# A change to a kernel

A Trainium2 kernel in raw Bass. Each change is traced through the code before it is run; then its result is given, and at the end why.

## The kernel

This version passes the check below. Parts that the changes do not touch are left out, as marked.

~~~python
import concourse.bass as bass
from concourse import mybir
from contextlib import ExitStack
class Stage:
    def __init__(self, sem, per):
        self.sem, self.per = sem, per
    def at(self, b, k):
        return b * self.per + (k + 1)
def mamba_moe_retention(nc: bass.Bass, x, w_bf, w_dt, vec_bf, w_f, vec_f, ffn_bias, w1, w2, out):
    fp32 = mybir.dt.float32
    bf16 = mybir.dt.bfloat16
    i32 = mybir.dt.int32
    ALU = mybir.AluOpType
    ACT = mybir.ActivationFunctionType
    AX = mybir.AxisListType
    P = 128
    B, L, M = x.shape
    T = L // P
    C = 512
    H = L // C
    TC = C // P
    ND = 2
    N = 16
    TAPS = 4
    PAD = TAPS - 1
    R = w_dt.shape[0]
    E, _, F = w1.shape
    NF = F // P
    CAP = B * L // E
    S = H * N
    EPS = 1e-5
    FAR = 65536.0
    x_v = x.rearrange("b (t p) m -> b p t m", p=P)
    out_v = out.rearrange("b (h t p) m -> b h p t m", p=P, h=H)
    slot_x = nc.dram_tensor("slot_x", (E * CAP, M), fp32, kind="Internal").ap()
    slot_y = nc.dram_tensor("slot_y", (E * CAP, M), fp32, kind="Internal").ap()
    x1_d = nc.dram_tensor("x1_d", (B, P, T * M), fp32, kind="Internal").ap()
    slot_d = nc.dram_tensor("slot_d", (B, P, T), i32, kind="Internal").ap()
    gate_d = nc.dram_tensor("gate_d", (B, P, T), fp32, kind="Internal").ap()
    ctx = ExitStack()
    with ctx:
        def sb(name, shape, dt=fp32):
            return ctx.enter_context(nc.sbuf_tensor(name, shape, dt))
        def sem(name):
            return ctx.enter_context(nc.semaphore(name))
        stages = {}
        def stage(engine, name, per):
            s = Stage(sem(name), per)
            stages.setdefault(engine, []).append(s)
            return s
# ... lines 51 to 65 left out
        wq, wv, wo, wg_, wffT, aux1, aux2 = [wf[:, i * M:(i + 1) * M] for i in range(7)]
        w_gate = wf[:, 7 * M:7 * M + E]
        vecf = sb("vecf", [P, 3])
        lam, ln_g, ln_b = [vecf[:, i:i + 1] for i in range(3)]
        ffb = sb("ffb", [P, M])
        ffp = sb("ffp", [P, M])
        ffm = sb("ffm", [P, M])
        lam_row = sb("lam_row", [P, C])
        ident = sb("ident", [P, P])
        identb = sb("identb", [P, P], bf16)
        onesf = sb("onesf", [P, P])
# ... lines 77 to 85 left out
        X = sb("X", [P, T, M])
        st = sb("st", [P, T, 6])
        mv = sb("mv", [P, T, 2])
        ve = sb("ve", [P, T])
        rstd = sb("rstd", [P, T])
# ... lines 91 to 98 left out
        dtu = sb("dtu", [P, ND, L])
        sp_a = sb("sp_a", [P, ND, C])
        sp_l = sb("sp_l", [P, ND, C])
# ... lines 102 to 109 left out
        x1 = sb("x1", [P, T, M])
        xn1 = sb("xn1", [P, T, M])
# ... lines 112 to 115 left out
        r_sm = sb("r_sm", [P, T])
        gate = sb("gate", [P, T])
# ... lines 118 to 125 left out
        slot_f = sb("slot_f", [P, T])
        slot = sb("slot", [P, T], i32)
# ... lines 128 to 133 left out
        g_x1 = X
        g_y = x1
        x2 = xn1
        xn2T = xn1T
        state = dbu[:, 0, :, :]
        ret = dbu[:, 1, :, :]
        sgate = hs[:, 0, :, :]
        retn = hs[:, 1, :, :]
        retT = hc[:, 0, :, :]
        y4 = hc[:, 1, :, :]
        x3 = sb("x3", [P, T, M])
        xn = sb("xn", [P, T, M])
        xn3T = sp_a
        ffs = sp_l
        fft = sp_r
        res = dtu[:, :, 0:C]
        slot2 = sb("slot2", [P, T], i32)
        gate2 = sb("gate2", [P, T])
        st2 = sb("st2", [P, T, 6])
        mv2 = sb("mv2", [P, T, 2])
        ve2 = sb("ve2", [P, T])
        rstd2 = sb("rstd2", [P, T])
        bank = [ctx.enter_context(nc.psum_tensor(f"bank{i}", [P, C], fp32)) for i in range(8)]
# ... lines 157 to 161 left out
        x1_out, route_out, scattered = sem("x1_out"), sem("route_out"), sem("scattered")
# ... lines 163 to 166 left out
        l2_in, gathered, out_done = sem("l2_in"), sem("gathered"), sem("out_done")
        dve_fence, pool_fence, sp_fence = sem("dve_fence"), sem("pool_fence"), sem("sp_fence")
        c_pool, c_dve, c_act, c_pe, g_zero = sem("c_pool"), sem("c_dve"), sem("c_act"), sem("c_pe"), sem("g_zero")
# ... lines 170 to 184 left out
        x1d, stat1, aggr1, nrm1 = [stage("dve", n, k) for n, k in
                                   (("x1d", H), ("stat1", T), ("aggr1", T), ("nrm1", T))]
        eps2, rs2 = stage("pool", "eps2", 1), stage("pool", "rs2", 1)
        te1, exd = stage("act", "te1", H), stage("act", "exd", 1)
        route = stage("dve", "route", 18)
        etr, eup, edn = [stage("pe", n, k) for n, k in (("etr", 2), ("eup", 2 * NF), ("edn", 2))]
        ete, erl, eod = stage("dve", "ete", 2), stage("act", "erl", 2 * NF), stage("dve", "eod", 2)
        x2d, stat2, aggr2, nrm2, yst, yag, ynr = [
            stage("dve", n, T) for n in ("x2d", "stat2", "aggr2", "nrm2", "yst", "yag", "ynr")]
        stat3, aggr3, nrm3 = [stage("dve", n, T) for n in ("stat3", "aggr3", "nrm3")]
        retd, stated, y4d, x3d, ffd, resd = [
            stage("dve", n, H) for n in ("retd", "stated", "y4d", "x3d", "ffd", "resd")]
        eps3, rs3, eps4, rs4, eps5, rs5 = [
            stage("pool", n, H) for n in ("eps3", "rs3", "eps4", "rs4", "eps5", "rs5")]
        tr2, qvg, trY, trN, oP, tr3, ffP = [
            stage("pe", n, H) for n in ("tr2", "qvg", "trY", "trN", "oP", "tr3", "ffP")]
        te2, sgd, aff, te3, fft_d = [stage("act", n, H) for n in ("te2", "sgd", "aff", "te3", "fft_d")]
        N_POOL, N_DVE = 13, 1 + 1 + ND * TAPS + 5
        block = ctx.enter_context(nc.Block())
        def credit(eng, engine):
            for s in stages[engine]:
                eng.sem_inc(s.sem, 1)
        def wait(eng, s, b, k):
            eng.wait_ge(s.sem, s.at(b, k))
        def fence(eng, own):
            eng.sem_inc(own, 1)
        @block.sync
        def _(sp):
            sp.dma_start(vbf[:, :], vec_bf).then_inc(vbf_in, 16)
            sp.dma_start(wbf[:, :], w_bf).then_inc(wbf_in, 16)
            sp.dma_start(wdt[:, :], w_dt).then_inc(wdt_in, 16)
            with sp.Fori(0, B) as b:
                wait(sp, x1d, b, 0)
                fence(sp, sp_fence)
                sp.dma_start(X[:, :, :], x_v[bass.ds(b, 1)].squeeze(0)).then_inc(x_in, 16)
                sp.wait_ge(x_in, b * 16 + 16)
                fence(sp, sp_fence)
                wait(sp, x1d, b, H)
                fence(sp, sp_fence)
                sp.dma_start(x1_d[bass.ds(b, 1)].squeeze(0), x1[:, :, :].rearrange("p t m -> p (t m)")).then_inc(x1_out, 16)
                wait(sp, route, b, 18)
                fence(sp, sp_fence)
                sp.dma_start(slot_d[bass.ds(b, 1)].squeeze(0), slot[:, :]).then_inc(route_out, 16)
                sp.dma_start(gate_d[bass.ds(b, 1)].squeeze(0), gate[:, :]).then_inc(route_out, 16)
                sp.wait_ge(x1_out, b * 16 + 16)
                fence(sp, sp_fence)
                sp.wait_ge(route_out, b * 32 + 32)
                fence(sp, sp_fence)
            sp.wait_ge(scattered, 16 * B * T)
            with sp.Fori(0, E // 2) as e:
                for k in range(2):
                    wait(sp, eup, e, NF * k)
                    fence(sp, sp_fence)
                    sp.dma_start(ew1[:, k, :], w1[bass.ds(2 * e + k, 1)].squeeze(0)).then_inc(w1_in[k], 16)
                    wait(sp, etr, e, k)
                    fence(sp, sp_fence)
                    sp.dma_start(ex[:, k, :].rearrange("p (t m) -> p t m", t=TC),
                                 slot_x[bass.ds((2 * e + k) * CAP, CAP), :].rearrange("(t p) m -> p t m", p=P)).then_inc(ex_in[k], 16)
                    wait(sp, edn, e, k)
                    fence(sp, sp_fence)
                    sp.dma_start(ew2[:, k, :].rearrange("p (f m) -> p f m", f=NF),
                                 w2[bass.ds(2 * e + k, 1)].squeeze(0).rearrange("(f p) m -> p f m", p=P)).then_inc(w2_in[k], 16)
                for k in range(2):
                    wait(sp, eod, e, k + 1)
                    fence(sp, sp_fence)
                    sp.dma_start(slot_y[bass.ds((2 * e + k) * CAP, CAP), :].rearrange("(t p) m -> p t m", p=P),
                                 eo[:, k, :].rearrange("p (t m) -> p t m", t=TC)).then_inc(eo_out[k], 16)
                for k in range(2):
                    sp.wait_ge(eo_out[k], e * 16 + 16)
                    fence(sp, sp_fence)
            with sp.Fori(0, B) as b:
                wait(sp, x2d, b, 0)
                fence(sp, sp_fence)
                sp.dma_start(g_x1[:, :, :].rearrange("p t m -> p (t m)"), x1_d[bass.ds(b, 1)].squeeze(0)).then_inc(l2_in, 16)
                sp.dma_start(slot2[:, :], slot_d[bass.ds(b, 1)].squeeze(0)).then_inc(l2_in, 16)
                sp.dma_start(gate2[:, :], gate_d[bass.ds(b, 1)].squeeze(0)).then_inc(l2_in, 16)
                sp.wait_ge(l2_in, b * 48 + 48)
                fence(sp, sp_fence)
                for h in range(H):
                    wait(sp, resd, b, h + 1)
                    fence(sp, sp_fence)
                    sp.dma_start(out_v[bass.ds(b, 1), h].squeeze(0), res[:, h, :].rearrange("p (t m) -> p t m", t=TC)).then_inc(out_done, 16)
                    sp.wait_ge(out_done, b * (16 * H) + 16 * (h + 1))
                    fence(sp, sp_fence)
            sp.wait_ge(out_done, 16 * B * H)
        @block.gpsimd
        def _(pool):
            credit(pool, "pool")
            pool.memset(identb[:, :], 0.0).then_inc(c_pool, 1)
            pool.memset(ident[:, :], 0.0).then_inc(c_pool, 1)
            pool.memset(sel[:, :, :], 0.0).then_inc(c_pool, 1)
            pool.memset(tri[:, :], 0.0).then_inc(c_pool, 1)
            pool.memset(half_neg[:, :], -0.5).then_inc(c_pool, 1)
# ... lines 278 to 293 left out
            def inv_sqrt(vin, vtmp, vout, s_var, k_var, s_eps, s_out, b, k, cols):
                wait(pool, s_var, b, k_var)
                fence(pool, pool_fence)
                pool.tensor_scalar(vtmp, vin, EPS, None, ALU.add).then_inc(s_eps.sem, 1)
                wait(pool, s_eps, b, k + 1)
                pool.tensor_tensor(vout, vtmp, half_neg[:, 0:cols], ALU.pow).then_inc(s_out.sem, 1)
            with pool.Fori(0, B) as b:
# ... lines 301 to 315 left out
                for t in range(T):
                    pool.indirect_dma_start(slot_x, bass.IndirectOffsetOnAxis(slot[:, t:t + 1], 0), xn1[:, t, :], None,
                                            bounds_check=E * CAP - 1, oob_is_err=False).then_inc(scattered, 16)
                pool.wait_ge(scattered, b * (16 * T) + 16 * T)
            for k in range(2):
                pool.wait_ge(eo_out[k], 16 * (E // 2))
            with pool.Fori(0, B) as b:
                wait(pool, x2d, b, 0)
                fence(pool, pool_fence)
                pool.memset(g_y[:, :, :], 0.0).then_inc(g_zero, 1)
                pool.wait_ge(g_zero, b + 1)
                pool.wait_ge(l2_in, b * 48 + 48)
                fence(pool, pool_fence)
                for t in range(T):
                    pool.indirect_dma_start(g_y[:, t, :], None, slot_y, bass.IndirectOffsetOnAxis(slot2[:, t:t + 1], 0),
                                            bounds_check=E * CAP - 1, oob_is_err=False).then_inc(gathered, 16)
                for h in range(H):
                    ts = slice(h * TC, (h + 1) * TC)
                    inv_sqrt(mv2[:, ts, 1], ve2[:, ts], rstd2[:, ts], aggr2, TC * (h + 1), eps3, rs3, b, h, TC)
                    inv_sqrt(mv2[:, ts, 1], ve2[:, ts], rstd2[:, ts], yag, TC * (h + 1), eps4, rs4, b, h, TC)
                    inv_sqrt(mv2[:, ts, 1], ve2[:, ts], rstd2[:, ts], aggr3, TC * (h + 1), eps5, rs5, b, h, TC)
        @block.scalar
        def _(act):
            credit(act, "act")
            act.dma_start(wf[:, :], w_f).then_inc(wf_in, 16)
            act.dma_start(vecf[:, :], vec_f).then_inc(vecf_in, 16)
            act.dma_start(ffb[:, :], ffn_bias).then_inc(ffb_in, 16)
            act.wait_ge(c_dve, 1)
            act.dma_start(slot_x.rearrange("(t p) m -> p t m", p=P),
# ... lines 345 to 398 left out
            with act.Fori(0, B) as b:
                for h in range(H):
                    cs = slice(h * C, (h + 1) * C)
                    wait(act, tr2, b, h + 1)
                    act.activation(xn2T[:, cs], bank[0][:, :], ACT.Copy).then_inc(te2.sem, 1)
                    wait(act, qvg, b, h + 1)
                    act.activation(sgate[:, h, :], bank[3][:, :], ACT.Silu).then_inc(sgd.sem, 1)
                    wait(act, trN, b, h + 1)
                    act.activation(retT[:, h, :], bank[5][:, :], ACT.Identity, bias=ln_b, scale=ln_g).then_inc(aff.sem, 1)
                    wait(act, tr3, b, h + 1)
                    act.activation(xn3T[:, h, :], bank[0][:, :], ACT.Copy).then_inc(te3.sem, 1)
                    wait(act, ffd, b, h + 1)
                    act.activation(fft[:, h, :], ffs[:, h, :], ACT.Tanh).then_inc(fft_d.sem, 1)
        @block.vector
        def _(dve):
            credit(dve, "dve")
            dve.memset(zrow[:, :], 0.0).then_inc(c_dve, 1)
            dve.wait_ge(vbf_in, 16)
            dve.tensor_copy(vf[:, :], vbf[:, :]).then_inc(c_dve, 1)
            dve.wait_ge(c_dve, 2)
            dve.wait_ge(c_pool, N_POOL)
# ... lines 420 to 428 left out
            def layer_norm(src, stv, mvv, rsv, dst, ks, s_st, s_ag, s_rs, rs_k, s_nr, b, k0):
                n = len(ks)
                for t in ks:
                    dve.bn_stats(stv[:, t, :], src(t)).then_inc(s_st.sem, 1)
                wait(dve, s_st, b, k0 + n)
                fence(dve, dve_fence)
                for t in ks:
                    dve.bn_aggr(mvv[:, t, :], stv[:, t, :]).then_inc(s_ag.sem, 1)
                wait(dve, s_ag, b, k0 + n)
                wait(dve, s_rs, b, rs_k)
                for t in ks:
                    dve.tensor_scalar(dst(t), src(t), mvv[:, t, 0:1], rsv[:, t:t + 1], ALU.subtract, ALU.mult).then_inc(s_nr.sem, 1)
            with dve.Fori(0, B) as b:
# ... lines 442 to 467 left out
                for s in range(S):
# ... lines 469 to 486 left out
                    if n == N - 1:
                        for d in range(ND):
# ... lines 489 to 494 left out
                            dve.tensor_tensor(yg[:, d, h * C:(h + 1) * C], y1[:, d, :], sz[:, d, h * C:(h + 1) * C],
                                              ALU.mult).then_inc(ygd.sem, 1)
                for h in range(H):
                    wait(dve, outp, b, h + 1)
                    dve.tensor_tensor(x1[:, h * TC:(h + 1) * TC, :], X[:, h * TC:(h + 1) * TC, :],
                                      bank[6 + h][:, :].rearrange("p (t m) -> p t m", t=TC), ALU.add).then_inc(x1d.sem, 1)
                wait(dve, x1d, b, H)
                layer_norm(lambda t: x1[:, t, :], st, mv, rstd, lambda t: xn1[:, t, :], range(T),
                           stat1, aggr1, rs2, 1, nrm1, b, 0)
                q = [0]
                def step(ins):
                    ins.then_inc(route.sem, 1)
                    q[0] += 1
                    wait(dve, route, b, q[0])
                def over_e(v):
                    return v.unsqueeze(2).to_broadcast([P, T, E])
# ... lines 511 to 521 left out
                step(dve.reciprocal(gate[:, :], r_sm[:, :]))
# ... lines 523 to 534 left out
                step(dve.tensor_tensor(loc[:, :, :], loc[:, :, :], mask[:, :, :], ALU.mult))
                dve.reduce_sum(slot_f[:, :], te(loc[:, :, :]), AX.X).then_inc(c_dve, 1)
                dve.wait_ge(c_dve, b + (N_DVE + 1))
                step(dve.tensor_copy(slot[:, :], slot_f[:, :]))
            with dve.Fori(0, E // 2) as e:
# ... lines 540 to 547 left out
            dve.tensor_scalar(lam_row[:, :], onesf[:, 0:1].to_broadcast([P, C]), lam, None, ALU.mult).then_inc(c_dve, 1)
            dve.wait_ge(c_pe, 1)
            dve.tensor_copy(ffp[:, :], bank[0][:, 0:M]).then_inc(c_dve, 1)
            dve.wait_ge(c_pe, 2)
            dve.tensor_copy(ffm[:, :], bank[1][:, 0:M]).then_inc(c_dve, 1)
            dve.wait_ge(c_dve, N_DVE + B + 3)
            with dve.Fori(0, B) as b:
                dve.wait_ge(gathered, b * (16 * T) + 16 * T)
                dve.wait_ge(l2_in, b * 48 + 48)
                for t in range(T):
                    dve.scalar_tensor_tensor(x2[:, t, :], g_y[:, t, :], gate2[:, t:t + 1], g_x1[:, t, :],
                                             ALU.mult, ALU.add).then_inc(x2d.sem, 1)
                wait(dve, x2d, b, T)
                for h in range(H):
                    ks = range(h * TC, (h + 1) * TC)
                    t4 = lambda v: v.rearrange("p (t m) -> p t m", t=TC)
                    layer_norm(lambda t: x2[:, t, :], st2, mv2, rstd2, lambda t: xn[:, t, :], ks,
                               stat2, aggr2, rs3, h + 1, nrm2, b, h * TC)
                    wait(dve, qvg, b, h + 1)
                    dve.tensor_tensor_scan(state[:, h, :], lam_row[:, :], bank[1][:, :],
                                           0.0 if h == 0 else state[:, h - 1, C - 1:C], ALU.mult, ALU.add).then_inc(stated.sem, 1)
                    wait(dve, stated, b, h + 1)
                    dve.tensor_tensor(ret[:, h, :], state[:, h, :], bank[2][:, :], ALU.mult).then_inc(retd.sem, 1)
                    wait(dve, trY, b, h + 1)
                    layer_norm(lambda t: bank[4][:, (t % TC) * M:(t % TC + 1) * M], st2, mv2, rstd2,
                               lambda t: retn[:, h, (t % TC) * M:(t % TC + 1) * M], ks,
                               yst, yag, rs4, h + 1, ynr, b, h * TC)
                    wait(dve, aff, b, h + 1)
                    wait(dve, sgd, b, h + 1)
                    dve.tensor_tensor(y4[:, h, :], retT[:, h, :], sgate[:, h, :], ALU.mult).then_inc(y4d.sem, 1)
                    wait(dve, oP, b, h + 1)
                    dve.tensor_tensor(x3[:, h * TC:(h + 1) * TC, :], x2[:, h * TC:(h + 1) * TC, :], t4(bank[6][:, :]), ALU.add).then_inc(x3d.sem, 1)
                    wait(dve, x3d, b, h + 1)
                    layer_norm(lambda t: x3[:, t, :], st2, mv2, rstd2, lambda t: xn[:, t, :], ks,
                               stat3, aggr3, rs5, h + 1, nrm3, b, h * TC)
                    wait(dve, ffP, b, h + 1)
                    dve.tensor_tensor(t4(ffs[:, h, :]), t4(bank[7][:, :]), ffb[:, :].unsqueeze(1).to_broadcast([P, TC, M]), ALU.add).then_inc(ffd.sem, 1)
                    wait(dve, fft_d, b, h + 1)
                    dve.tensor_tensor(t4(res[:, h, :]), x3[:, h * TC:(h + 1) * TC, :], t4(fft[:, h, :]), ALU.add).then_inc(resd.sem, 1)
        @block.tensor
        def _(pe):
            credit(pe, "pe")
            pe.wait_ge(c_pool, N_POOL)
            pe.wait_ge(wbf_in, 16)
            pe.wait_ge(wdt_in, 16)
# ... lines 593 to 631 left out
                def row(bk, j, h):
                    return pe.matmul(bank[bk][:, :], sel[:, j, :], bct[:, h * C:(h + 1) * C], start=True, stop=True)
# ... lines 634 to 695 left out
            wait(pe, eod, E // 2 - 1, 2)
            pe.matmul(bank[0][:, 0:M], aux1, wffT, start=True, stop=True).then_inc(c_pe, 1)
            pe.wait_ge(c_dve, N_DVE + B + 2)
            pe.matmul(bank[1][:, 0:M], ffp[:, :], aux2, start=True, stop=True).then_inc(c_pe, 1)
            pe.wait_ge(c_dve, N_DVE + B + 3)
            with pe.Fori(0, B) as b:
                for h in range(H):
                    cs = slice(h * C, (h + 1) * C)
                    wait(pe, nrm2, b, TC * (h + 1))
                    wait(pe, te3, b, h)
                    for t in range(TC):
                        last = pe.transpose(bank[0][:, t * P:(t + 1) * P], xn[:, h * TC + t, :], ident[:, :])
                    last.then_inc(tr2.sem, 1)
                    wait(pe, te2, b, h + 1)
                    wait(pe, retd, b, h)
                    pe.matmul(bank[1][:, :], wv, xn2T[:, cs], start=True, stop=True)
                    pe.matmul(bank[2][:, :], wq, xn2T[:, cs], start=True, stop=True)
                    wait(pe, sgd, b, h)
                    pe.matmul(bank[3][:, :], wg_, xn2T[:, cs], start=True, stop=True).then_inc(qvg.sem, 1)
                    wait(pe, retd, b, h + 1)
                    for t in range(TC):
                        last = pe.transpose(bank[4][:, t * P:(t + 1) * P], ret[:, h, t * P:(t + 1) * P], ident[:, :])
                    last.then_inc(trY.sem, 1)
                    wait(pe, ynr, b, TC * (h + 1))
                    for t in range(TC):
                        last = pe.transpose(bank[5][:, t * P:(t + 1) * P], retn[:, h, t * M:(t + 1) * M], ident[:, :])
                    last.then_inc(trN.sem, 1)
                    wait(pe, y4d, b, h + 1)
                    for t in range(TC):
                        last = pe.matmul(bank[6][:, t * M:(t + 1) * M], y4[:, h, t * P:(t + 1) * P], wo, start=True, stop=True)
                    last.then_inc(oP.sem, 1)
                    wait(pe, nrm3, b, TC * (h + 1))
                    for t in range(TC):
                        last = pe.transpose(bank[0][:, t * P:(t + 1) * P], xn[:, h * TC + t, :], ident[:, :])
                    last.then_inc(tr3.sem, 1)
                    wait(pe, te3, b, h + 1)
                    for t in range(TC):
                        last = pe.matmul(bank[7][:, t * M:(t + 1) * M], xn3T[:, h, t * P:(t + 1) * P], ffm[:, :], start=True, stop=True)
                    last.then_inc(ffP.sem, 1)
def kernel(**inputs):
# ... lines 736 to 740 left out
    P = 128
    def by_part(v):
        d = v.shape[0] // P
        return v.reshape(d, P, -1).transpose(1, 0, 2).reshape(P, -1)
    arrays = {
# ... lines 746 to 753 left out
        "ffn_bias": np.tile(a["L1_ffn_bias"][None, :], (P, 1)),
# ... lines 755 to 759 left out
    args = [nc.dram_tensor(k, v.shape, mb.dt.from_np(v.dtype), kind="ExternalInput").ap() for k, v in arrays.items()]
    out = nc.dram_tensor("out", a["L0_attn_x"].shape, mb.dt.float32, kind="ExternalOutput").ap()
# ... lines 762 to 764 left out
~~~

## The check

Each version is built for the chip and then run in the instruction-level simulator with its race detector on. The run must end, and the outputs must be finite and agree with the reference within bounds. A version can fail by a data race, a semaphore race, a deadlock, NaN or inf, wrong values, a read of memory that it has not written, or a refusal by the build. The simulator fills memory that was never written with NaN and refuses most reads of bytes that still belong to an earlier tile.

## Change 1, to the kernel above

~~~diff
--- before.py
+++ after.py
@@ -34,9 +34,6 @@
     out_v = out.rearrange("b (h t p) m -> b h p t m", p=P, h=H)
     slot_x = nc.dram_tensor("slot_x", (E * CAP, M), fp32, kind="Internal").ap()
     slot_y = nc.dram_tensor("slot_y", (E * CAP, M), fp32, kind="Internal").ap()
-    x1_d = nc.dram_tensor("x1_d", (B, P, T * M), fp32, kind="Internal").ap()
-    slot_d = nc.dram_tensor("slot_d", (B, P, T), i32, kind="Internal").ap()
-    gate_d = nc.dram_tensor("gate_d", (B, P, T), fp32, kind="Internal").ap()
     ctx = ExitStack()
     with ctx:
         def sb(name, shape, dt=fp32):
@@ -67,7 +64,7 @@
         w_gate = wf[:, 7 * M:7 * M + E]
         vecf = sb("vecf", [P, 3])
         lam, ln_g, ln_b = [vecf[:, i:i + 1] for i in range(3)]
-        ffb = sb("ffb", [P, M])
+        ffb = sb("ffb", [1, C])
         ffp = sb("ffp", [P, M])
         ffm = sb("ffm", [P, M])
         lam_row = sb("lam_row", [P, C])
@@ -107,14 +104,15 @@
         carry = sb("carry", [P, N, ND])
         y1 = sb("y1", [P, ND, C], bf16)
         yg = sb("yg", [P, ND, L], bf16)
-        x1 = sb("x1", [P, T, M])
+        xa = sb("xa", [P, B * T, M])
+        slot_all = sb("slot_all", [P, B * T], i32)
+        gate_all = sb("gate_all", [P, B * T])
         xn1 = sb("xn1", [P, T, M])
         xn1T = sb("xn1T", [P, L])
         r_mx = sb("r_mx", [P, T])
         r_sh = sb("r_sh", [P, T, E])
         r_ex = sb("r_ex", [P, T, E])
         r_sm = sb("r_sm", [P, T])
-        gate = sb("gate", [P, T])
         r_pr = sb("r_pr", [P, T, E])
         r_pm = sb("r_pm", [P, T])
         mask = sb("mask", [P, E, T], bf16)
@@ -131,9 +129,7 @@
         exT = sb("exT", [P, 2, C])
         eh = sb("eh", [P, NF, C])
         eo = sb("eo", [P, 2, TC * M])
-        g_x1 = X
-        g_y = x1
-        x2 = xn1
+        g_y = X
         xn2T = xn1T
         state = dbu[:, 0, :, :]
         ret = dbu[:, 1, :, :]
@@ -141,32 +137,31 @@
         retn = hs[:, 1, :, :]
         retT = hc[:, 0, :, :]
         y4 = hc[:, 1, :, :]
-        x3 = sb("x3", [P, T, M])
-        xn = sb("xn", [P, T, M])
+        x3 = dtu[:, :, :].rearrange("p d (t m) -> p (d t) m", m=M)
+        xn2 = xn1
+        xn3 = sb("xn3", [P, T, M])
         xn3T = sp_a
-        ffs = sp_l
         fft = sp_r
-        res = dtu[:, :, 0:C]
+        res = sp_l
         slot2 = sb("slot2", [P, T], i32)
-        gate2 = sb("gate2", [P, T])
-        st2 = sb("st2", [P, T, 6])
-        mv2 = sb("mv2", [P, T, 2])
-        ve2 = sb("ve2", [P, T])
-        rstd2 = sb("rstd2", [P, T])
+        ln_a, ln_y, ln_f = [[sb(f"{v}_{n}", shape) for v, shape in
+                             (("st", [P, T, 6]), ("mv", [P, T, 2]), ("ve", [P, T]), ("rs", [P, T]))]
+                            for n in ("a", "y", "f")]
         bank = [ctx.enter_context(nc.psum_tensor(f"bank{i}", [P, C], fp32)) for i in range(8)]
         bank2b = bank[2][:, :].bitcast(bf16)
         wbf_in, wdt_in, vbf_in, wf_in, vecf_in, ffb_in = [
             sem(n) for n in ("wbf_in", "wdt_in", "vbf_in", "wf_in", "vecf_in", "ffb_in")]
         x_in = sem("x_in")
         slots_zeroed = sem("slots_zeroed")
-        x1_out, route_out, scattered = sem("x1_out"), sem("route_out"), sem("scattered")
+        scattered = sem("scattered")
         w1_in = [sem("w1_in0"), sem("w1_in1")]
         w2_in = [sem("w2_in0"), sem("w2_in1")]
         ex_in = [sem("ex_in0"), sem("ex_in1")]
         eo_out = [sem("eo_out0"), sem("eo_out1")]
-        l2_in, gathered, out_done = sem("l2_in"), sem("gathered"), sem("out_done")
+        gathered = [sem("gathered0"), sem("gathered1")]
+        out_done = [sem("out_done0"), sem("out_done1")]
         dve_fence, pool_fence, sp_fence = sem("dve_fence"), sem("pool_fence"), sem("sp_fence")
-        c_pool, c_dve, c_act, c_pe, g_zero = sem("c_pool"), sem("c_dve"), sem("c_act"), sem("c_pe"), sem("g_zero")
+        c_pool, c_dve, c_act, c_pe, g_zero = sem("c_pool"), sem("c_dve"), sem("c_act"), sem("c_pe"), sem("c_pool2")
         stat, aggr, nrm = stage("dve", "stat", T), stage("dve", "aggr", T), stage("dve", "nrm", T)
         eps1, rs1 = stage("pool", "eps1", 1), stage("pool", "rs1", 1)
         xtr, inp, conv, xpr, dtp = [stage("pe", n, k) for n, k in
@@ -186,19 +181,18 @@
                                    (("x1d", H), ("stat1", T), ("aggr1", T), ("nrm1", T))]
         eps2, rs2 = stage("pool", "eps2", 1), stage("pool", "rs2", 1)
         te1, exd = stage("act", "te1", H), stage("act", "exd", 1)
-        route = stage("dve", "route", 18)
+        route, slotd = stage("dve", "route", 18), stage("dve", "slotd", 1)
         etr, eup, edn = [stage("pe", n, k) for n, k in (("etr", 2), ("eup", 2 * NF), ("edn", 2))]
         ete, erl, eod = stage("dve", "ete", 2), stage("act", "erl", 2 * NF), stage("dve", "eod", 2)
-        x2d, stat2, aggr2, nrm2, yst, yag, ynr = [
-            stage("dve", n, T) for n in ("x2d", "stat2", "aggr2", "nrm2", "yst", "yag", "ynr")]
-        stat3, aggr3, nrm3 = [stage("dve", n, T) for n in ("stat3", "aggr3", "nrm3")]
-        retd, stated, y4d, x3d, ffd, resd = [
-            stage("dve", n, H) for n in ("retd", "stated", "y4d", "x3d", "ffd", "resd")]
-        eps3, rs3, eps4, rs4, eps5, rs5 = [
-            stage("pool", n, H) for n in ("eps3", "rs3", "eps4", "rs4", "eps5", "rs5")]
-        tr2, qvg, trY, trN, oP, tr3, ffP = [
-            stage("pe", n, H) for n in ("tr2", "qvg", "trY", "trN", "oP", "tr3", "ffP")]
-        te2, sgd, aff, te3, fft_d = [stage("act", n, H) for n in ("te2", "sgd", "aff", "te3", "fft_d")]
+        x2d, stat2, aggr2, nrm2, yst, yag, ynr, stat3, aggr3, nrm3 = [
+            stage("dve", n, T) for n in ("x2d", "stat2", "aggr2", "nrm2", "yst", "yag", "ynr", "stat3", "aggr3", "nrm3")]
+        retd, stated, y4d, x3d = [stage("dve", n, H) for n in ("retd", "stated", "y4d", "x3d")]
+        eps3, rs3, eps4, rs4, eps5, rs5, resd = [
+            stage("pool", n, H) for n in ("eps3", "rs3", "eps4", "rs4", "eps5", "rs5", "resd")]
+        gprep = stage("pool", "gprep", 2)
+        tr2, vq, gp, trY, trN, oP, tr3, ffP = [
+            stage("pe", n, H) for n in ("tr2", "vq", "gp", "trY", "trN", "oP", "tr3", "ffP")]
+        te2, sgd, aff, te3, fftd = [stage("act", n, H) for n in ("te2", "sgd", "aff", "te3", "fftd")]
         N_POOL, N_DVE = 13, 1 + 1 + ND * TAPS + 5
         block = ctx.enter_context(nc.Block())
         def credit(eng, engine):
@@ -218,17 +212,6 @@
                 fence(sp, sp_fence)
                 sp.dma_start(X[:, :, :], x_v[bass.ds(b, 1)].squeeze(0)).then_inc(x_in, 16)
                 sp.wait_ge(x_in, b * 16 + 16)
-                fence(sp, sp_fence)
-                wait(sp, x1d, b, H)
-                fence(sp, sp_fence)
-                sp.dma_start(x1_d[bass.ds(b, 1)].squeeze(0), x1[:, :, :].rearrange("p t m -> p (t m)")).then_inc(x1_out, 16)
-                wait(sp, route, b, 18)
-                fence(sp, sp_fence)
-                sp.dma_start(slot_d[bass.ds(b, 1)].squeeze(0), slot[:, :]).then_inc(route_out, 16)
-                sp.dma_start(gate_d[bass.ds(b, 1)].squeeze(0), gate[:, :]).then_inc(route_out, 16)
-                sp.wait_ge(x1_out, b * 16 + 16)
-                fence(sp, sp_fence)
-                sp.wait_ge(route_out, b * 32 + 32)
                 fence(sp, sp_fence)
             sp.wait_ge(scattered, 16 * B * T)
             with sp.Fori(0, E // 2) as e:
@@ -253,20 +236,12 @@
                     sp.wait_ge(eo_out[k], e * 16 + 16)
                     fence(sp, sp_fence)
             with sp.Fori(0, B) as b:
-                wait(sp, x2d, b, 0)
-                fence(sp, sp_fence)
-                sp.dma_start(g_x1[:, :, :].rearrange("p t m -> p (t m)"), x1_d[bass.ds(b, 1)].squeeze(0)).then_inc(l2_in, 16)
-                sp.dma_start(slot2[:, :], slot_d[bass.ds(b, 1)].squeeze(0)).then_inc(l2_in, 16)
-                sp.dma_start(gate2[:, :], gate_d[bass.ds(b, 1)].squeeze(0)).then_inc(l2_in, 16)
-                sp.wait_ge(l2_in, b * 48 + 48)
-                fence(sp, sp_fence)
                 for h in range(H):
                     wait(sp, resd, b, h + 1)
                     fence(sp, sp_fence)
-                    sp.dma_start(out_v[bass.ds(b, 1), h].squeeze(0), res[:, h, :].rearrange("p (t m) -> p t m", t=TC)).then_inc(out_done, 16)
-                    sp.wait_ge(out_done, b * (16 * H) + 16 * (h + 1))
-                    fence(sp, sp_fence)
-            sp.wait_ge(out_done, 16 * B * H)
+                    sp.dma_start(out_v[bass.ds(b, 1), h].squeeze(0), res[:, h, :].rearrange("p (t m) -> p t m", t=TC)).then_inc(out_done[h], 16)
+            for h in range(H):
+                sp.wait_ge(out_done[h], 16 * B)
         @block.gpsimd
         def _(pool):
             credit(pool, "pool")
@@ -319,21 +294,41 @@
                 pool.wait_ge(scattered, b * (16 * T) + 16 * T)
             for k in range(2):
                 pool.wait_ge(eo_out[k], 16 * (E // 2))
-            with pool.Fori(0, B) as b:
+            def gather(b):
                 wait(pool, x2d, b, 0)
                 fence(pool, pool_fence)
-                pool.memset(g_y[:, :, :], 0.0).then_inc(g_zero, 1)
-                pool.wait_ge(g_zero, b + 1)
-                pool.wait_ge(l2_in, b * 48 + 48)
+                pool.memset(g_y[:, :, :], 0.0).then_inc(gprep.sem, 1)
+                pool.tensor_copy(slot2[:, :], slot_all[:, bass.ds(b * T, T)]).then_inc(gprep.sem, 1)
+                wait(pool, gprep, b, 2)
                 fence(pool, pool_fence)
                 for t in range(T):
                     pool.indirect_dma_start(g_y[:, t, :], None, slot_y, bass.IndirectOffsetOnAxis(slot2[:, t:t + 1], 0),
-                                            bounds_check=E * CAP - 1, oob_is_err=False).then_inc(gathered, 16)
+                                            bounds_check=E * CAP - 1, oob_is_err=False).then_inc(gathered[t // TC], 16)
+            def norms(ln, s_var, s_eps, s_out, b):
                 for h in range(H):
                     ts = slice(h * TC, (h + 1) * TC)
-                    inv_sqrt(mv2[:, ts, 1], ve2[:, ts], rstd2[:, ts], aggr2, TC * (h + 1), eps3, rs3, b, h, TC)
-                    inv_sqrt(mv2[:, ts, 1], ve2[:, ts], rstd2[:, ts], yag, TC * (h + 1), eps4, rs4, b, h, TC)
-                    inv_sqrt(mv2[:, ts, 1], ve2[:, ts], rstd2[:, ts], aggr3, TC * (h + 1), eps5, rs5, b, h, TC)
+                    inv_sqrt(ln[1][:, ts, 1], ln[2][:, ts], ln[3][:, ts], s_var, TC * (h + 1), s_eps, s_out, b, h, TC)
+            def results(b):
+                for h in range(H):
+                    wait(pool, fftd, b, h + 1)
+                    fence(pool, pool_fence)
+                    pool.tensor_tensor(res[:, h, :], x3[:, h * TC:(h + 1) * TC, :].rearrange("p t m -> p (t m)"), fft[:, h, :], ALU.add).then_inc(resd.sem, 1)
+            gather(0)
+            norms(ln_a, aggr2, eps3, rs3, 0)
+            gather(1)
+            with pool.Fori(1, B - 1) as b:
+                norms(ln_y, yag, eps4, rs4, b - 1)
+                norms(ln_a, aggr2, eps3, rs3, b)
+                gather(b + 1)
+                norms(ln_f, aggr3, eps5, rs5, b - 1)
+                results(b - 1)
+            norms(ln_y, yag, eps4, rs4, B - 2)
+            norms(ln_a, aggr2, eps3, rs3, B - 1)
+            norms(ln_f, aggr3, eps5, rs5, B - 2)
+            results(B - 2)
+            norms(ln_y, yag, eps4, rs4, B - 1)
+            norms(ln_f, aggr3, eps5, rs5, B - 1)
+            results(B - 1)
         @block.scalar
         def _(act):
             credit(act, "act")
@@ -396,19 +391,30 @@
                         wait(act, edn, e, k)
                         act.activation(eh[:, f, :], bank[2 + f][:, :], ACT.Relu).then_inc(erl.sem, 1)
             act.preload_act_table_set("silu_and_others")
-            with act.Fori(0, B) as b:
-                for h in range(H):
-                    cs = slice(h * C, (h + 1) * C)
+            def mixer_in(b):
+                for h in range(H):
                     wait(act, tr2, b, h + 1)
-                    act.activation(xn2T[:, cs], bank[0][:, :], ACT.Copy).then_inc(te2.sem, 1)
-                    wait(act, qvg, b, h + 1)
+                    act.activation(xn2T[:, h * C:(h + 1) * C], bank[0][:, :], ACT.Copy).then_inc(te2.sem, 1)
+                for h in range(H):
+                    wait(act, gp, b, h + 1)
                     act.activation(sgate[:, h, :], bank[3][:, :], ACT.Silu).then_inc(sgd.sem, 1)
+            def mixer_affine(b):
+                for h in range(H):
                     wait(act, trN, b, h + 1)
-                    act.activation(retT[:, h, :], bank[5][:, :], ACT.Identity, bias=ln_b, scale=ln_g).then_inc(aff.sem, 1)
+                    act.activation(retT[:, h, :], bank[6][:, :], ACT.Identity, bias=ln_b, scale=ln_g).then_inc(aff.sem, 1)
+            def feed_forward(b):
+                for h in range(H):
                     wait(act, tr3, b, h + 1)
                     act.activation(xn3T[:, h, :], bank[0][:, :], ACT.Copy).then_inc(te3.sem, 1)
-                    wait(act, ffd, b, h + 1)
-                    act.activation(fft[:, h, :], ffs[:, h, :], ACT.Tanh).then_inc(fft_d.sem, 1)
+                    wait(act, ffP, b, h + 1)
+                    act.activation(fft[:, h, :], bank[6][:, :], ACT.Tanh).then_inc(fftd.sem, 1)
+            mixer_in(0)
+            with act.Fori(1, B) as b:
+                mixer_affine(b - 1)
+                mixer_in(b)
+                feed_forward(b - 1)
+            mixer_affine(B - 1)
+            feed_forward(B - 1)
         @block.vector
         def _(dve):
             credit(dve, "dve")
@@ -496,10 +502,11 @@
                                               ALU.mult).then_inc(ygd.sem, 1)
                 for h in range(H):
                     wait(dve, outp, b, h + 1)
-                    dve.tensor_tensor(x1[:, h * TC:(h + 1) * TC, :], X[:, h * TC:(h + 1) * TC, :],
+                    dve.tensor_tensor(xa[:, bass.ds(b * T + h * TC, TC), :], X[:, h * TC:(h + 1) * TC, :],
                                       bank[6 + h][:, :].rearrange("p (t m) -> p t m", t=TC), ALU.add).then_inc(x1d.sem, 1)
                 wait(dve, x1d, b, H)
-                layer_norm(lambda t: x1[:, t, :], st, mv, rstd, lambda t: xn1[:, t, :], range(T),
+                fence(dve, dve_fence)
+                layer_norm(lambda t: xa[:, bass.ds(b * T + t, 1), :].rearrange("p t m -> p (t m)"), st, mv, rstd, lambda t: xn1[:, t, :], range(T),
                            stat1, aggr1, rs2, 1, nrm1, b, 0)
                 q = [0]
                 def step(ins):
@@ -519,7 +526,8 @@
                 step(dve.tensor_tensor(te(mask[:, :, :]), r_pr[:, :, :], over_e(r_pm[:, :]), ALU.is_equal))
                 wait(dve, exd, b, 1)
                 step(dve.reduce_sum(r_sm[:, :], r_ex[:, :, :], AX.X))
-                step(dve.reciprocal(gate[:, :], r_sm[:, :]))
+                fence(dve, dve_fence)
+                step(dve.reciprocal(gate_all[:, bass.ds(b * T, T)], r_sm[:, :]))
                 cum = bank[5][:, 0:E * T].rearrange("p (e t) -> p e t", t=T)
                 tot = bank[5][:, E * T:2 * E * T]
                 wait(dve, cnt, b, 1)
@@ -535,6 +543,7 @@
                 step(dve.tensor_tensor(loc[:, :, :], loc[:, :, :], mask[:, :, :], ALU.mult))
                 dve.reduce_sum(slot_f[:, :], te(loc[:, :, :]), AX.X).then_inc(c_dve, 1)
                 dve.wait_ge(c_dve, b + (N_DVE + 1))
+                dve.tensor_scalar(slot_all[:, bass.ds(b * T, T)], slot_f[:, :], 1.0, None, ALU.mult).then_inc(slotd.sem, 1)
                 step(dve.tensor_copy(slot[:, :], slot_f[:, :]))
             with dve.Fori(0, E // 2) as e:
                 for k in range(2):
@@ -551,39 +560,86 @@
             dve.wait_ge(c_pe, 2)
             dve.tensor_copy(ffm[:, :], bank[1][:, 0:M]).then_inc(c_dve, 1)
             dve.wait_ge(c_dve, N_DVE + B + 3)
-            with dve.Fori(0, B) as b:
-                dve.wait_ge(gathered, b * (16 * T) + 16 * T)
-                dve.wait_ge(l2_in, b * 48 + 48)
-                for t in range(T):
-                    dve.scalar_tensor_tensor(x2[:, t, :], g_y[:, t, :], gate2[:, t:t + 1], g_x1[:, t, :],
+            def t4(v):
+                return v.rearrange("p (t m) -> p t m", t=TC)
+            def ln_stats(src, ln, h, s_st, s_ag, b):
+                for t in range(h * TC, (h + 1) * TC):
+                    dve.bn_stats(ln[0][:, t, :], src(t)).then_inc(s_st.sem, 1)
+                wait(dve, s_st, b, TC * (h + 1))
+                fence(dve, dve_fence)
+                for t in range(h * TC, (h + 1) * TC):
+                    dve.bn_aggr(ln[1][:, t, :], ln[0][:, t, :]).then_inc(s_ag.sem, 1)
+            def ln_apply(src, dst, ln, h, s_ag, s_rs, s_nr, b):
+                wait(dve, s_ag, b, TC * (h + 1))
+                wait(dve, s_rs, b, h + 1)
+                for t in range(h * TC, (h + 1) * TC):
+                    dve.tensor_scalar(dst(t), src(t), ln[1][:, t, 0:1], ln[3][:, t:t + 1], ALU.subtract, ALU.mult).then_inc(s_nr.sem, 1)
+            def x2_of(b):
+                return lambda t: xa[:, bass.ds(b * T + t, 1), :].rearrange("p t m -> p (t m)")
+            ret_of = lambda t: bank[4 + t // TC][:, (t % TC) * M:(t % TC + 1) * M]
+            retn_of = lambda t: retn[:, t // TC, (t % TC) * M:(t % TC + 1) * M]
+            def take_rows(b, h):
+                dve.wait_ge(gathered[h], b * (16 * TC) + 16 * TC)
+                for t in range(h * TC, (h + 1) * TC):
+                    dve.scalar_tensor_tensor(x2_of(b)(t), g_y[:, t, :], gate_all[:, bass.ds(b * T + t, 1)], x2_of(b)(t),
                                              ALU.mult, ALU.add).then_inc(x2d.sem, 1)
-                wait(dve, x2d, b, T)
-                for h in range(H):
-                    ks = range(h * TC, (h + 1) * TC)
-                    t4 = lambda v: v.rearrange("p (t m) -> p t m", t=TC)
-                    layer_norm(lambda t: x2[:, t, :], st2, mv2, rstd2, lambda t: xn[:, t, :], ks,
-                               stat2, aggr2, rs3, h + 1, nrm2, b, h * TC)
-                    wait(dve, qvg, b, h + 1)
-                    dve.tensor_tensor_scan(state[:, h, :], lam_row[:, :], bank[1][:, :],
-                                           0.0 if h == 0 else state[:, h - 1, C - 1:C], ALU.mult, ALU.add).then_inc(stated.sem, 1)
-                    wait(dve, stated, b, h + 1)
-                    dve.tensor_tensor(ret[:, h, :], state[:, h, :], bank[2][:, :], ALU.mult).then_inc(retd.sem, 1)
-                    wait(dve, trY, b, h + 1)
-                    layer_norm(lambda t: bank[4][:, (t % TC) * M:(t % TC + 1) * M], st2, mv2, rstd2,
-                               lambda t: retn[:, h, (t % TC) * M:(t % TC + 1) * M], ks,
-                               yst, yag, rs4, h + 1, ynr, b, h * TC)
-                    wait(dve, aff, b, h + 1)
-                    wait(dve, sgd, b, h + 1)
-                    dve.tensor_tensor(y4[:, h, :], retT[:, h, :], sgate[:, h, :], ALU.mult).then_inc(y4d.sem, 1)
-                    wait(dve, oP, b, h + 1)
-                    dve.tensor_tensor(x3[:, h * TC:(h + 1) * TC, :], x2[:, h * TC:(h + 1) * TC, :], t4(bank[6][:, :]), ALU.add).then_inc(x3d.sem, 1)
-                    wait(dve, x3d, b, h + 1)
-                    layer_norm(lambda t: x3[:, t, :], st2, mv2, rstd2, lambda t: xn[:, t, :], ks,
-                               stat3, aggr3, rs5, h + 1, nrm3, b, h * TC)
-                    wait(dve, ffP, b, h + 1)
-                    dve.tensor_tensor(t4(ffs[:, h, :]), t4(bank[7][:, :]), ffb[:, :].unsqueeze(1).to_broadcast([P, TC, M]), ALU.add).then_inc(ffd.sem, 1)
-                    wait(dve, fft_d, b, h + 1)
-                    dve.tensor_tensor(t4(res[:, h, :]), x3[:, h * TC:(h + 1) * TC, :], t4(fft[:, h, :]), ALU.add).then_inc(resd.sem, 1)
+                wait(dve, x2d, b, TC * (h + 1))
+                fence(dve, dve_fence)
+                ln_stats(x2_of(b), ln_a, h, stat2, aggr2, b)
+            def norm_rows(b, h):
+                ln_apply(x2_of(b), lambda t: xn2[:, t, :], ln_a, h, aggr2, rs3, nrm2, b)
+            def retain(b, h):
+                wait(dve, vq, b, h + 1)
+                dve.tensor_tensor_scan(state[:, h, :], lam_row[:, :], bank[1][:, :],
+                                       0.0 if h == 0 else state[:, h - 1, C - 1:C], ALU.mult, ALU.add).then_inc(stated.sem, 1)
+                wait(dve, stated, b, h + 1)
+                wait(dve, trY, b, 0)
+                dve.tensor_tensor(ret[:, h, :], state[:, h, :], bank[2][:, :], ALU.mult).then_inc(retd.sem, 1)
+            def ret_stats(b, h):
+                wait(dve, trY, b, h + 1)
+                fence(dve, dve_fence)
+                ln_stats(ret_of, ln_y, h, yst, yag, b)
+            def ret_norm(b, h):
+                ln_apply(ret_of, retn_of, ln_y, h, yag, rs4, ynr, b)
+            def gate_ret(b, h):
+                wait(dve, aff, b, h + 1)
+                wait(dve, sgd, b, h + 1)
+                dve.tensor_tensor(y4[:, h, :], retT[:, h, :], sgate[:, h, :], ALU.mult).then_inc(y4d.sem, 1)
+            def residual(b, h):
+                wait(dve, oP, b, h + 1)
+                wait(dve, resd, b, 0)
+                dve.tensor_tensor(x3[:, h * TC:(h + 1) * TC, :], xa[:, bass.ds(b * T + h * TC, TC), :], t4(bank[7][:, :]), ALU.add).then_inc(x3d.sem, 1)
+                wait(dve, x3d, b, h + 1)
+                fence(dve, dve_fence)
+                ln_stats(lambda t: x3[:, t, :], ln_f, h, stat3, aggr3, b)
+            def norm_ff(b, h):
+                ln_apply(lambda t: x3[:, t, :], lambda t: xn3[:, t, :], ln_f, h, aggr3, rs5, nrm3, b)
+            for h in range(H):
+                take_rows(0, h)
+            for h in range(H):
+                norm_rows(0, h)
+            for h in range(H):
+                retain(0, h)
+            with dve.Fori(1, B) as b:
+                ret_stats(b - 1, 0)
+                ret_stats(b - 1, 1)
+                take_rows(b, 0)
+                ret_norm(b - 1, 0)
+                ret_norm(b - 1, 1)
+                take_rows(b, 1)
+                norm_rows(b, 0)
+                norm_rows(b, 1)
+                gate_ret(b - 1, 0)
+                gate_ret(b - 1, 1)
+                retain(b, 0)
+                residual(b - 1, 0)
+                retain(b, 1)
+                residual(b - 1, 1)
+                norm_ff(b - 1, 0)
+                norm_ff(b - 1, 1)
+            for f in (ret_stats, ret_norm, gate_ret, residual, norm_ff):
+                for h in range(H):
+                    f(B - 1, h)
         @block.tensor
         def _(pe):
             credit(pe, "pe")
@@ -698,40 +754,81 @@
             pe.wait_ge(c_dve, N_DVE + B + 2)
             pe.matmul(bank[1][:, 0:M], ffp[:, :], aux2, start=True, stop=True).then_inc(c_pe, 1)
             pe.wait_ge(c_dve, N_DVE + B + 3)
-            with pe.Fori(0, B) as b:
-                for h in range(H):
-                    cs = slice(h * C, (h + 1) * C)
-                    wait(pe, nrm2, b, TC * (h + 1))
-                    wait(pe, te3, b, h)
-                    for t in range(TC):
-                        last = pe.transpose(bank[0][:, t * P:(t + 1) * P], xn[:, h * TC + t, :], ident[:, :])
-                    last.then_inc(tr2.sem, 1)
-                    wait(pe, te2, b, h + 1)
-                    wait(pe, retd, b, h)
-                    pe.matmul(bank[1][:, :], wv, xn2T[:, cs], start=True, stop=True)
-                    pe.matmul(bank[2][:, :], wq, xn2T[:, cs], start=True, stop=True)
-                    wait(pe, sgd, b, h)
-                    pe.matmul(bank[3][:, :], wg_, xn2T[:, cs], start=True, stop=True).then_inc(qvg.sem, 1)
-                    wait(pe, retd, b, h + 1)
-                    for t in range(TC):
-                        last = pe.transpose(bank[4][:, t * P:(t + 1) * P], ret[:, h, t * P:(t + 1) * P], ident[:, :])
-                    last.then_inc(trY.sem, 1)
-                    wait(pe, ynr, b, TC * (h + 1))
-                    for t in range(TC):
-                        last = pe.transpose(bank[5][:, t * P:(t + 1) * P], retn[:, h, t * M:(t + 1) * M], ident[:, :])
-                    last.then_inc(trN.sem, 1)
-                    wait(pe, y4d, b, h + 1)
-                    for t in range(TC):
-                        last = pe.matmul(bank[6][:, t * M:(t + 1) * M], y4[:, h, t * P:(t + 1) * P], wo, start=True, stop=True)
-                    last.then_inc(oP.sem, 1)
-                    wait(pe, nrm3, b, TC * (h + 1))
-                    for t in range(TC):
-                        last = pe.transpose(bank[0][:, t * P:(t + 1) * P], xn[:, h * TC + t, :], ident[:, :])
-                    last.then_inc(tr3.sem, 1)
-                    wait(pe, te3, b, h + 1)
-                    for t in range(TC):
-                        last = pe.matmul(bank[7][:, t * M:(t + 1) * M], xn3T[:, h, t * P:(t + 1) * P], ffm[:, :], start=True, stop=True)
-                    last.then_inc(ffP.sem, 1)
+            def rows_T(b, h, first=False):
+                wait(pe, nrm2, b, TC * (h + 1))
+                if not first:
+                    wait(pe, te3, b - 1, 0)
+                wait(pe, te2, b, h)
+                for t in range(TC):
+                    last = pe.transpose(bank[0][:, t * P:(t + 1) * P], xn2[:, h * TC + t, :], ident[:, :])
+                last.then_inc(tr2.sem, 1)
+            def project(b, h):
+                cs = slice(h * C, (h + 1) * C)
+                wait(pe, te2, b, h + 1)
+                wait(pe, retd, b, h)
+                pe.matmul(bank[1][:, :], wv, xn2T[:, cs], start=True, stop=True)
+                pe.matmul(bank[2][:, :], wq, xn2T[:, cs], start=True, stop=True).then_inc(vq.sem, 1)
+                wait(pe, sgd, b, h)
+                pe.matmul(bank[3][:, :], wg_, xn2T[:, cs], start=True, stop=True).then_inc(gp.sem, 1)
+            def ret_T(b, h):
+                wait(pe, retd, b, h + 1)
+                wait(pe, ynr, b, 0)
+                for t in range(TC):
+                    last = pe.transpose(bank[4 + h][:, t * P:(t + 1) * P], ret[:, h, t * P:(t + 1) * P], ident[:, :])
+                last.then_inc(trY.sem, 1)
+            def retn_T(b, h):
+                wait(pe, ynr, b, TC * (h + 1))
+                if h == 0:
+                    wait(pe, fftd, b, 0)
+                else:
+                    wait(pe, aff, b, h)
+                for t in range(TC):
+                    last = pe.transpose(bank[6][:, t * P:(t + 1) * P], retn[:, h, t * M:(t + 1) * M], ident[:, :])
+                last.then_inc(trN.sem, 1)
+            def project_out(b, h):
+                wait(pe, y4d, b, h + 1)
+                wait(pe, x3d, b, h)
+                for t in range(TC):
+                    last = pe.matmul(bank[7][:, t * M:(t + 1) * M], y4[:, h, t * P:(t + 1) * P], wo, start=True, stop=True)
+                last.then_inc(oP.sem, 1)
+            def feed(b, h, after):
+                wait(pe, nrm3, b, TC * (h + 1))
+                after()
+                for t in range(TC):
+                    last = pe.transpose(bank[0][:, t * P:(t + 1) * P], xn3[:, h * TC + t, :], ident[:, :])
+                last.then_inc(tr3.sem, 1)
+                if h == 0:
+                    wait(pe, aff, b, H)
+                else:
+                    wait(pe, fftd, b, h)
+                pe.matmul(bank[6][:, :], onesf[0:1, :], ffb[:, :], start=True, stop=False)
+                wait(pe, te3, b, h + 1)
+                for t in range(TC):
+                    last = pe.matmul(bank[6][:, t * M:(t + 1) * M], xn3T[:, h, t * P:(t + 1) * P], ffm[:, :], start=False, stop=(t == TC - 1))
+                last.then_inc(ffP.sem, 1)
+            rows_T(0, 0, True)
+            rows_T(0, 1, True)
+            for h in range(H):
+                project(0, h)
+                ret_T(0, h)
+            with pe.Fori(1, B) as b:
+                retn_T(b - 1, 0)
+                retn_T(b - 1, 1)
+                rows_T(b, 0)
+                project(b, 0)
+                project_out(b - 1, 0)
+                rows_T(b, 1)
+                project(b, 1)
+                ret_T(b, 0)
+                project_out(b - 1, 1)
+                feed(b - 1, 0, lambda: wait(pe, te2, b, H))
+                ret_T(b, 1)
+                feed(b - 1, 1, lambda: wait(pe, te3, b - 1, 1))
+            for f in (retn_T, project_out):
+                for h in range(H):
+                    f(B - 1, h)
+            for h in range(H):
+                feed(B - 1, h, lambda: wait(pe, te3, B - 1, h))
 def kernel(**inputs):
     import numpy as np
     import concourse.bacc as bacc
@@ -751,7 +848,7 @@
         "w_f": np.concatenate([a["L1_attn_Wq"].T, a["L1_attn_Wv"].T, a["L1_attn_Wo"].T, a["L1_attn_Wg"].T,
                                a["L1_ffn_weight"].T, a["L1_ffn_aux_weight1"], a["L1_ffn_aux_weight2"], a["L0_ffn_wg"]], 1),
         "vec_f": np.stack([np.repeat(a["L1_attn_decay"][:, 1, 0], P // a["L1_attn_decay"].shape[0]), a["L1_attn_ln_g"], a["L1_attn_ln_b"]], 1),
-        "ffn_bias": np.tile(a["L1_ffn_bias"][None, :], (P, 1)),
+        "ffn_bias": np.tile(a["L1_ffn_bias"], 4)[None, :],
         "w1": a["L0_ffn_w1"],
         "w2": a["L0_ffn_w2"],
     }
~~~

### Trace

1. The hunks in order.
   - DRAM spills `x1_d`, `slot_d`, `gate_d` go. `ffb` becomes `[1, C]`.
   - `xa`, `slot_all`, `gate_all` hold all B batches; `x1`, `gate` go.
   - Aliases change: `g_y = X`, `x3` over `dtu`, `xn2 = xn1`, `res = sp_l`. Statistics split into `ln_a`, `ln_y`, `ln_f`.
   - Semaphores: `x1_out`, `route_out`, `l2_in` go; `gathered` and `out_done` become pairs. `resd` moves to pool; `gprep`, `slotd`, `vq`, `gp`, `fftd` are new.
   - SP loses its spill and reload blocks and the in-loop `out_done` wait.
   - Pool, ACT, DVE and PE loops become pipelines with batch b-1 and batch b interleaved. Banks 4 to 7 are reassigned, and the bias enters bank 6 by a matmul.
   - Host: `ffn_bias` becomes one row tiled 4 times.

2. Shapes. The code gives C = 512, H = 2, TC = 4, so T = 8 and M = 128. `np.tile(..., 4)[None, :]` is (1, 512), which matches `ffb` `[1, C]`. `onesf[0:1, :]` by `ffb` is K=1, giving 128 by 512, one bank. `x3` views `dtu` as 16 rows of 128 and uses rows 0 to 7. The size of `xa` depends on B, which is not printed, so no space total can be formed. The DVE wait on `ffb_in` is probably in omitted lines.

3. Does bank 6 accumulate properly? The bias matmul has `start=True` over all 512 columns, and the four slices follow with `start=False`. The Trainium skill's PSUM page says the first flag clears the bank's bits and sets those it writes, so later matmuls add. No other group opens in bank 6 between them on PE.

4. Is bank 6 safe between uses? `retn_T(b-1,0)` waits `fftd` at (b-1)*2+1, so both Tanh reads of b-2 are done. `retn_T(b-1,1)` waits aff(b-1,1), `feed(b-1,0)` waits aff(b-1,2), and `feed(b-1,1)` waits fftd(b-1,1). Each reader precedes the next writer.

5. Bank 0. `rows_T(b,0)` waits te3(b-1,0), so the copies of b-2 are done. `rows_T(b,1)` waits te2(b,1). `feed(b-1,0)` waits te2(b,2) and `feed(b-1,1)` waits te3(b-1,1). The epilogue lambda is called at once with the current h. Banks 1 and 2 follow `retd`, bank 3 `sgd`, banks 4 and 5 `ynr(b,0)`, bank 7 `x3d(b,h)`. All ordered.

6. Does the new interleaving deadlock? In trip b, DVE does ret_stats(b-1), whose ret_T(b-1,1) was issued by PE in the previous trip. `take_rows(b)` needs gather(b), issued by pool a trip earlier. Pool's `gather(b+1)` waits x2d for all of b, which DVE posts before norm_rows(b). PE's `project_out(b-1,0)` needs gate_ret(b-1,0), which DVE runs before retain(b,0). `feed(b-1,0)` sits before `ret_T(b,1)`, but norm_ff(b-1) needs only retain(b,1), residual(b-1,1) and rs5, none of which needs ret_T(b,1). ACT's `feed_forward(b-1)` comes after mixer_in(b), which needs gp(b,2), already issued by PE. First trip b=1: gather(0) and gather(1) are in the prologue; `resd(0,0)` is met by the credit. No cycle appears.

7. Can `sgate` be overwritten early? ACT writes sgate for b while gate_ret(b-1) reads it. For h=0, ACT has already waited tr2(b,2), and PE issues rows_T(b,1) after `project_out(b-1,0)`, which waits y4d(b-1,1). For h=1, gp(b,2) follows `wait(pe, retd, b, 1)`, and that retd comes after gate_ret(b-1,1) on DVE. The VectorE page says the next op does not start until the pipe empties, so the read is finished. Closed.

8. Gather buffers. `gather(b+1)` overwrites `g_y` and `slot2` after x2d(b+1,0), and those x2d follow `gathered[0]` and `gathered[1]` for b. Counts: 4 DMAs of 16 per half, waited as b*64+64, with only one batch in flight per semaphore. `slot_all` is written before the `route` step that reaches 18, and pool's phase one is partly omitted, but `eo_out` and the expert phase put DVE's work before gather(0).

9. Statistics buffers. `rs3` for b is written after aggr2(b), which follows trY(b-1), after nrm2(b-1). For `ln_y`, trY(b) follows ynr(b-1). For `ln_f`, residual(b) waits resd(b,0), after nrm3(b-1). `xn2T`, `retT`, `retn` and `y4` are likewise released through gp, y4d, aff and oP. `x3` and `fft` are released by the `resd` wait in `residual`.

10. What releases `res`? Pool writes it:
   `wait(pool, fftd, b, h + 1)`, a fence, then `pool.tensor_tensor(res[:, h, :], ...).then_inc(resd.sem, 1)`.
   SP reads it: `wait(sp, resd, b, h + 1)`, then `sp.dma_start(out_v[...], res[:, h, :]...).then_inc(out_done[h], 16)`.
   `res` is `sp_l`, with one slot per h and no batch index. Batch 0 writes res[:,0] and raises resd to 2 with the credit; SP starts the store of res[:,0]. Batch 1 writes the same res[:,0] after fftd(1,1), value 4.

11. Does any path lead from that store to the second write? `out_done[h]` is waited only in SP's tail, `sp.wait_ge(out_done[h], 16 * B)`. fftd(1,1) comes from ACT, after ffP from PE, after nrm3 from DVE, after resd(1,0) from pool. That chain shows pool finished batch 0's results, not that SP's DMA read them. SP posts nothing else the other engines wait for in this phase, apart from its private `sp_fence`.

12. Was an indirect path removed? Before, SP waited `out_done` after each store, then loaded `l2_in` for the next batch, and DVE waited `l2_in` before any later `res` write. Both links are gone. The DMA page gives completion ordering by the semaphore only, so the store of batch b-1 and pool's write for batch b are unordered. The bodies using B-2 and B-1 both run, so the pair occurs at least once per half. The tail wait covers every store, but the earlier ones only after Pool has written `res` again.

13. Weighing. The PSUM, gather, statistics and ordering questions close. The open fault is the reuse of `res` in SBUF by GpSimd while SP's output DMA may still be reading it. The long trip between writes would often leave the values right, yet no semaphore orders the two, which is what the race detector looks for. The forecast is a data race on `sp_l`.

Verdict before the run: it fails with a data race (chance of passing: 8 in 100).

### Result

The version failed with a data race.

~~~text
RaceCondition: Single-core race (core 0)
WRITE(sp_l) without proper synchronization with prior op READ(sp_l) that updates out_done0 to 16, but this WRITE only waited on out_done0 >= 0. The prior op is SDMA packets on HWDGE queue of SP (qSPDynamicHW) engines 0,1,2,3,4,5,6,7,8,9,10,11,12,13,14,15 (#39 on engine 0).
Prior Instruction I-168 :  SP DMACopy out=[dt.float32@out_set:R[SP_tmp_166][[128, 128], [16384, 4], [1, 128]], R64[SP_bcreg1_lo:SP_bcreg1_hi]] in=[dt.float32@sp_l_set:[[1024, 128], [128, 4], [1, 128]], R64[SP_bcreg1_lo:SP_bcreg1_hi]] queue=qSPDynamicHW mode=Copy oob_is_err=True cce_op=AluOpType.bypass single_packet=False ant_dge_precooked=True  update:S[out_done0]+=16
Current Instruction I-812 :  PL TensorTensor out=[dt.float32@sp_l_set:[[1024, 128], [1, 512]]] in=[dt.float32@dtu_set:[[2048, 128], [1, 512]], dt.float32@sp_r_set:[[1024, 128], [1, 512]]] op=AluOpType.add  update:S[resd]++1
~~~

## Trying a fix

Steps 10 to 12 found this fault: `sp_l` is `res`, I-168 is SP's store raising `out_done0` to 16, and I-812 is Pool's add in `results`, with `out_done0 >= 0` as its only knowledge. Pool must learn that each store ended before reusing `res`, in both halves.

~~~diff
--- before.py
+++ after.py
@@ -314,4 +314,7 @@
                     fence(pool, pool_fence)
                     pool.tensor_tensor(res[:, h, :], x3[:, h * TC:(h + 1) * TC, :].rearrange("p t m -> p (t m)"), fft[:, h, :], ALU.add).then_inc(resd.sem, 1)
+                for h in range(H):
+                    pool.wait_ge(out_done[h], b * 16 + 16)
+                fence(pool, pool_fence)
             gather(0)
             norms(ln_a, aggr2, eps3, rs3, 0)
~~~

After batch b's two adds, Pool waits for `b * 16 + 16` on each `out_done`, so the next batch's adds follow the stores. A later store needs a later `resd`, so its increment is ordered after this wait. SP's stores need only `resd`, already posted, so no deadlock cycle appears. No memory is added. The remaining risk is a second race in the pipeline that this one hid, perhaps around `sgate`. Chance of passing: 80 in 100.

The patched version passed the check.

The pass confirms that Pool's wait on both `out_done` semaphores orders the reuse of `res`, though the patched version was not run on a chip. It cures the fault. The wait stands straight after the adds, so Pool's next `norms` and gather no longer overlap the stores; just before the next batch's adds would have been late enough. No other printed place shows the slip.

## Why change 1 failed

The rule is on the Trainium skill's DMA page: only the full completion semaphore shows that a transfer has finished. The original kernel protected its `res`, then in `dtu`, through removed lines: SP waited on `out_done` before the next batch's loads under `l2_in`, on which DVE waited before writing. The fault is real on a chip too: a store still reading when Pool writes could send the next batch's bytes. How often that happens was not measured.

The trace in hindsight. The forecast before the run was right, and steps 10 to 12 decided it. Their numbers hold: `resd` is 2 after batch 0's first write, and `fftd` at (1, 1) is 2 + 2 = 4.

Step 7 is false in "the next op does not start until the pipe empties": the VectorE page adds that a next op that is not held starts earlier. That sentence therefore did not close the order for `sgate[:, 1, :]`. The patched version passed with those lines unchanged, which settles the check, not the chip.

Step 2's wait on `ffb_in` and part of step 8 rested on left-out lines. Step 13's "often leave the values right" is a guess, not run.

To carry over. When a change drops a wait on a DMA that reads an SBUF slot, and an engine instruction later refills that slot, follow the refill's waits back and check that one reaches that DMA's completion semaphore.
